# The second-to-last attention step's probability transpose, moved onto the block-transpose and DRAM-scratch path across all five engine queues

A Trainium2 kernel in raw Bass, reviewed for correctness before it was run.

## The reference

~~~python
import numpy as np
import jax
import jax.numpy as jnp
def _softmax(x, axis=-1):
    return jax.nn.softmax(x, axis=axis)
def _gelu(x):
    return jax.nn.gelu(x, approximate=True)
def _silu(x):
    return jax.nn.silu(x)
def _sigmoid(x):
    return jax.nn.sigmoid(x)
def _layernorm(x, axis=-1, eps=1e-05):
    m = jnp.mean(x, axis=axis, keepdims=True)
    v = jnp.var(x, axis=axis, keepdims=True)
    return (x - m) / jnp.sqrt(v + eps)
def _scatter_add(tgt, idx, src, axis=0):
    return tgt.at[idx].add(src)
def _segment_sum(src, seg, n):
    return jax.ops.segment_sum(src, seg, n)
kernel_name = 'mk_xattn_seq_d1_seqx_r4_bcb896'
def setup_inputs(seed: int=0):
    np.random.seed(seed)
    _w = jnp.asarray
    def _rec_inputs():
        import jax
        import jax.numpy as jnp
        _rk = jax.random.key(seed)
        x = -0.0009896 + 1 * jax.random.normal(jax.random.fold_in(_rk, 1), (8, 256, 256), jnp.float32)
        _lenS = 256 - jax.random.randint(jax.random.fold_in(_rk, 7), (8,), 0, max(1, 256 // 4) + 1, jnp.int32)
        _lenS2 = 256 - jax.random.randint(jax.random.fold_in(_rk, 8), (8,), 0, max(1, 256 // 4) + 1, jnp.int32)
        _ctx_768P = jax.random.normal(jax.random.fold_in(_rk, 11), (8, 16, 192), jnp.float32)
        _ctx_768c = jax.random.dirichlet(jax.random.fold_in(_rk, 511), 0.3 * jnp.ones((16,), jnp.float32), (8, 256))
        _ctx_768t = jnp.einsum('bsk,bkd->bsd', _ctx_768c, _ctx_768P)
        _ctx_768t = _ctx_768t * jax.lax.rsqrt(jnp.mean(jnp.square(_ctx_768t)) + 1e-12) * 0.953939
        ctx_768 = 0.00095986 + 0.999812 * (_ctx_768t + 0.3 * jax.random.normal(jax.random.fold_in(_rk, 611), (8, 256, 192), jnp.float32))
        _validS = jnp.arange(256)[None, :] < _lenS[:, None]
        _validS2 = jnp.arange(256)[None, :] < _lenS2[:, None]
        _causal = jnp.tril(jnp.ones((256, 256), dtype=bool))
        mask_BxS2_if1 = jnp.where(jnp.ones((8, 256), dtype=bool), 1, 0).astype(jnp.int32)
        return (x, ctx_768, mask_BxS2_if1)
    x, ctx_768, mask_BxS2_if1 = _rec_inputs()
    def _L0_xattn_setup():
        import jax, jax.numpy as jnp
        import numpy as np
        import math
        H = 8
        D = 256
        D_I = 256
        D_L = 192
        EPS = 1e-05
        key = jax.random.key(seed)
        ks = jax.random.split(key, 8)
        B, NQ, NK = (8, 196, 128)
        img_embed = jax.random.normal(ks[0], (B, NQ, D_I), dtype=jnp.float32)
        sent_embed = jax.random.normal(ks[1], (B, NK, D_L), dtype=jnp.float32)
        atten_mask = jnp.ones((B, NK), dtype=jnp.int32)
        Wq = jax.random.normal(ks[2], (D_I, H * D), dtype=jnp.float32) * (1.0 / math.sqrt(D_I))
        Wk = jax.random.normal(ks[3], (D_L, H * D), dtype=jnp.float32) * (1.0 / math.sqrt(D_L))
        Wv = jax.random.normal(ks[4], (D_L, H * D), dtype=jnp.float32) * (1.0 / math.sqrt(D_L))
        Wo = jax.random.normal(ks[5], (H * D, D_I), dtype=jnp.float32) * (1.0 / math.sqrt(H * D))
        gamma = jnp.ones((D_I,), dtype=jnp.float32)
        beta = jnp.zeros((D_I,), dtype=jnp.float32)
        return {'img_embed': img_embed, 'sent_embed': sent_embed, 'atten_mask': atten_mask, 'Wq': Wq, 'Wk': Wk, 'Wv': Wv, 'Wo': Wo, 'gamma': gamma, 'beta': beta}
    _L0_xattn_all = _L0_xattn_setup()
    _L0_xattn_in = {k: v for k, v in _L0_xattn_all.items() if k in ('Wq', 'Wk', 'Wv', 'Wo', 'gamma', 'beta')}
    del _L0_xattn_all
    return {'x': x, 'ctx_768': ctx_768, 'mask_BxS2_if1': mask_BxS2_if1, 'L0_xattn_Wq': _L0_xattn_in['Wq'], 'L0_xattn_Wk': _L0_xattn_in['Wk'], 'L0_xattn_Wv': _L0_xattn_in['Wv'], 'L0_xattn_Wo': _L0_xattn_in['Wo'], 'L0_xattn_gamma': _L0_xattn_in['gamma'], 'L0_xattn_beta': _L0_xattn_in['beta']}
def reference(x, ctx_768, mask_BxS2_if1, L0_xattn_Wq, L0_xattn_Wk, L0_xattn_Wv, L0_xattn_Wo, L0_xattn_gamma, L0_xattn_beta):
    import jax
    import jax.numpy as jnp
    def _L0_xattn_ref(img_embed, sent_embed, atten_mask, Wq, Wk, Wv, Wo, gamma, beta):
        import jax, jax.numpy as jnp
        import numpy as np
        import math
        H = 8
        D = 256
        D_I = 256
        D_L = 192
        EPS = 1e-05
        B = img_embed.shape[0]
        Q = (img_embed @ Wq).reshape(B, -1, H, D).transpose(0, 2, 1, 3)
        K = (sent_embed @ Wk).reshape(B, -1, H, D).transpose(0, 2, 1, 3)
        V = (sent_embed @ Wv).reshape(B, -1, H, D).transpose(0, 2, 1, 3)
        score = jnp.einsum('bhqd,bhkd->bhqk', Q, K) / math.sqrt(D)
        mask = (atten_mask != 0)[:, None, None, :]
        score = jnp.where(mask, score, -jnp.inf)
        attn = jax.nn.softmax(score, axis=-1)
        ctx = jnp.einsum('bhqk,bhkd->bqhd', attn, V).reshape(B, -1, H * D)
        out = ctx @ Wo + img_embed
        mu = jnp.mean(out, axis=-1, keepdims=True)
        var = jnp.var(out, axis=-1, keepdims=True)
        return (out - mu) * jax.lax.rsqrt(var + EPS) * gamma + beta
    x = _L0_xattn_ref(x, ctx_768, mask_BxS2_if1, L0_xattn_Wq, L0_xattn_Wk, L0_xattn_Wv, L0_xattn_Wo, L0_xattn_gamma, L0_xattn_beta)
    return x
_drawn_inputs = setup_inputs
def setup_inputs(seed=0):
    import zlib
    import numpy as np
    out = dict(_drawn_inputs(seed))
    spreads = {'L0_xattn_gamma': (1.0, 0.2), 'L0_xattn_beta': (0.0, 0.1)}
    factors = {}
    for name, (base, spread) in spreads.items():
        noise = np.random.default_rng([zlib.crc32(name.encode()), seed]).standard_normal(out[name].shape)
        drawn = base * np.exp(spread * noise) if base else spread * noise
        out[name] = jnp.asarray(drawn.astype(out[name].dtype))
    for name, factor in factors.items():
        out[name] = (out[name] * factor).astype(out[name].dtype)
    return out
~~~

## The kernel before

This version passed the check below.

Parts that the change does not touch are left out, as marked.

~~~python
from contextlib import ExitStack
import numpy as np
import concourse.bass as bass
from concourse import mybir
F32 = mybir.dt.float32
F32R = mybir.dt.float32r
I32 = mybir.dt.int32
ALU = mybir.AluOpType
ACT = mybir.ActivationFunctionType
P = 128
B = 8
S = 256
KV = 256
H = 8
D = 256
DI = 256
DL = 192
EPS = 1e-5
SCALE = 1.0 / D ** 0.5
UP = DL - P
PAIRS = H // 2
STEPS = B * PAIRS
QT = S // P
KT = KV // P
IT = DI // P
DT = D // P
PW = 2 * P + 2 * UP
MASKED = -3.0e38
WARMING = 4
LAG = 3
OUT_LAG = LAG + 1
SQ = 32
SQUARES = KV // SQ
ROWS = P // SQ
EARLY = 5
def attention_kernel(nc, xT, x, ctxT, ctx, mask, wqT, wkT, wvT, wo, gamma, beta, out, scratch):
    es = ExitStack()
    with es:
        def sb(name, shape, dt=F32):
            return es.enter_context(nc.sbuf_tensor(name, shape, dt))
        def bank(name, shape):
            return es.enter_context(nc.psum_tensor(name, shape, F32))
        def sem(name):
            return es.enter_context(nc.semaphore(name))
# ... lines 45 to 115 left out
        def places(name, t):
            if not (isinstance(t, int) and t == STEPS - 2):
                return {"tL": (tL_bank, tL_hi[:], tL_lo[:]),
                        "tU": (tU_bank, tU_hi[:], tU_lo[:])}[name]
# ... lines 120 to 134 left out
        out_stored = sem("out_stored")
        constants = sem("constants")
        zeros_made = sem("zeros_made")
        A_product = sem("A_product")
# ... lines 139 to 161 left out
        pT_in = [sem(f"pT_in{n}") for n in range(2)]
        pT_done = sem("pT_done")
        pT_hi_done = sem("pT_hi_done")
        pT_split = sem("pT_split")
        t_product = sem("t_product")
        t_hi_done = sem("t_hi_done")
# ... lines 168 to 185 left out
        def _(sp):
# ... lines 187 to 231 left out
            def load_residual(b):
                sp.wait_ge(out_bank_read, b + 1)
                load_x_res(b)
            def carry_squares(t, j, raw_free=True):
                sp.wait_ge(squares_done, 2 * t + 2)
                sp.dma_start(scratch[j].rearrange("i c k jj r -> (i c) (k jj r)"),
                             squares[:].rearrange("p s n r -> p (s n r)")).then_inc(squares_stored, 16)
                sp.wait_ge(squares_stored, 16 * t + 16)
                if raw_free:
                    sp.wait_ge(pT_split, 2 * (t - 2) + 2)
                for jj in range(ROWS):
                    sp.dma_start(pT_raw[j % 2][SQ * jj:SQ * (jj + 1)].rearrange("c k i n r -> c k i (n r)"),
                                 scratch[j][:, :, :, jj, :].rearrange("i c k r -> c k i r")).then_inc(pT_in[j % 2], 16)
            load_ahead(1)
            carry_squares(0, 0, raw_free=False)
            carry_squares(1, 1, raw_free=False)
            carry_squares(2, 2)
            carry_squares(3, 3)
            load_ctx_ahead(1)
            carry_squares(4, 0)
            with sp.Fori(1, B - 1) as b:
                load_ahead(b + 1)
                carry_squares(PAIRS * b + 1, 1)
                carry_squares(PAIRS * b + 2, 2)
                carry_squares(PAIRS * b + 3, 3)
                load_ctx_ahead(b + 1)
                load_residual(b)
                carry_squares(PAIRS * b + 4, 0)
                store_out(b - 1)
            carry_squares(STEPS - 3, 1)
            load_residual(B - 1)
            store_out(B - 2)
            for q in range(QT):
                sp.wait_ge(y_out_done, QT * (B - 1) + 1 + q)
                sp.dma_start(out[B - 1][:, q, :], y_last[:, q, :]).then_inc(out_stored, 16)
            sp.wait_ge(out_stored, 16 * (B + QT))
        @block.tensor
        def _(pe):
            def split_products(into, pairs, first=True, last=True, shared=False):
                for n, (stationary, moving) in enumerate(pairs):
                    ins = nc.tensor.matmul(into, stationary, moving, start=first and n == 0,
                                           stop=last and n == len(pairs) - 1, skip_group_check=shared)
                return ins
            def fold_A(h):
                if h < 2:
                    pe.wait_ge(q_head_in[h], 32)
                elif h % 2 == 0:
                    pe.wait_ge(q_weights_in[h // 2], 32)
                if h >= len(fold_banks):
                    pe.wait_ge(A_split, 2 * (h - len(fold_banks)) + 2)
                dst = fold_banks[h % len(fold_banks)][:].rearrange("p a c -> p (a c)")
                for i in range(IT):
                    for d in range(DT):
                        ins = nc.tensor.matmul(dst[:, i * DL:(i + 1) * DL],
                                               wq_raw[:, h * DT + d, i * P:(i + 1) * P],
                                               wk_raw[:, h * DT + d, :], start=d == 0, stop=d == DT - 1)
                ins.then_inc(A_product, 1)
            def fold_C(j):
                pe.wait_ge(o_weights_in[j], 32)
                if j == 0:
                    pe.wait_ge(A_split, 2 * H)
                if j >= 2:
                    pe.wait_ge(C_split, 2 * (PAIRS - 1 - j) + 2)
                lower, upper = fold_C_banks(j)
                for hh in range(2):
# ... lines 297 to 308 left out
            def query_products(t, j, b):
                if j == 0:
                    pe.wait_ge(xT_split, b + 1)
                col = j * PW
                def tile(into, at):
# ... lines 314 to 317 left out
                    return split_products(into, pairs)
                tile(gU_bank[:, 0, :], col + 2 * P).then_inc(g_product, 1)
                tile(gL_bank[:, 0, :], col)
                tile(gL_bank[:, 1, :], col + P).then_inc(g_product, 1)
            def scores(t, j, b, heads=(0, 1)):
                L_hi, L_lo, U = g_tiles(t)
                if j == 0:
                    pe.wait_ge(ctxT_split, b + 1)
                for hh in heads:
                    if hh == 0:
                        pe.wait_ge(g_hi_done, 3 * t + 3)
                        pe.wait_ge(g_split, 3 * t + 2)
                    for q in range(QT):
                        rows = slice(q * P, (q + 1) * P)
                        hi, lo, up = L_hi[:, hh, rows], L_lo[:, hh, rows], U[:, hh, rows]
                        split_products(score_bank[hh][:, q, :],
                                       [(up, ctxT_hi[:, 1, :]), (up, ctxT_lo[:, 1, :]),
                                        (hi, ctxT_hi[:, 0, :]), (hi, ctxT_lo[:, 0, :])], last=False)
                        if hh == 0 and q == 0:
                            pe.wait_ge(g_split, 3 * t + 3)
                        ins = split_products(score_bank[hh][:, q, :], [(lo, ctxT_hi[:, 0, :])], first=False)
                    ins.then_inc(scores_done, 1)
            def transposes(t):
                for hh in range(2):
                    pe.wait_ge(probs_done, 2 * t + 1 + hh)
                    if t == STEPS - 1:
                        pe.wait_ge(pT_split, 2 * t - 1 + hh)
                    for k in range(KT):
                        for q in range(QT):
                            ins = nc.tensor.transpose(pT_banks[hh][:, k, q * P:(q + 1) * P],
                                                      probs[t % 2][:, hh * QT + q, k * P:(k + 1) * P],
                                                      ident[:])
                    ins.then_inc(pT_done, 1)
            def context_products(t, j, b):
                if j == 0:
                    pe.wait_ge(C_split, 2 * (PAIRS - 1))
                    pe.wait_ge(ctx_split, 2 * b + 2)
                hi, lo, tL, tU = pT_hi[j % 2], pT_lo[j % 2], places("tL", t)[0], places("tU", t)[0]
                def halves(into, stationary, moving, first=False, last=False):
                    if isinstance(t, int) and t == 0:
                        return split_products(into[:], [(stationary, moving)], first=first, last=last)
                    for hh in range(2):
                        ins = split_products(into[:, hh, :], [(stationary, moving[:, hh, :])],
                                             first=first and hh == 0, last=last, shared=True)
                    return ins
                pe.wait_ge(pT_hi_done, 2 * t + 2)
                if isinstance(t, int) and t == STEPS - 1:
                    for k in range(KT):
                        halves(tU, ctxU[:, k, :], hi[:, k], first=k == 0)
                    pe.wait_ge(pT_split, 2 * t + 2)
                    for k in range(KT):
                        upper = halves(tU, ctxU[:, k, :], lo[:, k], last=k == KT - 1)
                    upper.then_inc(t_product, 1)
                    for k in range(KT):
                        halves(tL, ctxL_hi[:, k, :], hi[:, k], first=k == 0)
                        halves(tL, ctxL_lo[:, k, :], hi[:, k])
                        lower = halves(tL, ctxL_hi[:, k, :], lo[:, k], last=k == KT - 1)
                    lower.then_inc(t_product, 1)
                    return
                for k in range(KT):
                    halves(tL, ctxL_hi[:, k, :], hi[:, k], first=k == 0)
                    halves(tL, ctxL_lo[:, k, :], hi[:, k])
                if isinstance(t, int) and STEPS - 4 <= t < STEPS - 2:
                    pe.wait_ge(tU_summed, 2 * t)
                for k in range(KT):
                    halves(tU, ctxU[:, k, :], hi[:, k], first=k == 0)
                by_squares = not (isinstance(t, int) and t >= STEPS - 2)
                for k in range(KT):
                    pe.wait_ge(pT_split, 2 * t + (k + 1 if by_squares else 2))
                    end = k == KT - 1
                    lower = halves(tL, ctxL_hi[:, k, :], lo[:, k], last=end)
                    if end:
                        lower.then_inc(t_product, 1)
                    upper = halves(tU, ctxU[:, k, :], lo[:, k], last=end)
                upper.then_inc(t_product, 1)
            def output_lower(t, j, b, q):
                _, L_hi, L_lo = places("tL", t)
                own = isinstance(t, int) and t >= STEPS - PAIRS
                if j == 0 and q == (1 if own else 0):
                    pe.wait_ge(out_bank_read, b + 1)
                if j == 0:
                    pe.wait_ge(C_split, 2 * PAIRS)
                pe.wait_ge(t_split, 2 * t + 1)
                rows = slice(q * P, (q + 1) * P)
                pairs = []
                for hh in range(2):
                    hi, lo, h = L_hi[:, hh, rows], L_lo[:, hh, rows], 2 * j + hh
                    pairs += [(hi, CL_hi[:, h]), (hi, CL_lo[:, h]), (lo, CL_hi[:, h])]
                split_products(output(t, q), pairs, first=j == 0 and (q == 0 or own), last=False, shared=True)
            def output_upper(t, j, q):
                _, U_hi, U_lo = places("tU", t)
                pe.wait_ge(t_split, 2 * t + 2)
                rows = slice(q * P, (q + 1) * P)
                hi, lo = U_hi[:, rows], U_lo[:, rows]
# ... lines 412 to 423 left out
            def step(t, j, b, folds=()):
# ... lines 425 to 427 left out
                query_products(t + 1, ja, ba)
                if not (isinstance(t, int) and t < OUT_LAG):
                    output_products(t - OUT_LAG, j, b - 1)
                for pair in folds:
                    fold_C(pair)
                if not (isinstance(t, int) and t < LAG):
                    context_products(t - LAG, jb, bb)
            pe.wait_ge(zeros_made, 1)
            for _ in range(WARMING):
                nc.tensor.matmul(score_bank[0][:, 0, :], zeros[:, 0:P], zeros[:], start=True, stop=True)
            for h in range(H - 2):
                fold_A(h)
            pe.wait_ge(A_split, 4)
            query_products(0, 0, 0)
            for h in range(H - 2, H):
                fold_A(h)
            for t in range(PAIRS):
                step(t, t, 0, folds=[t])
            for t in range(PAIRS, PAIRS + 2):
                step(t, t % PAIRS, t // PAIRS)
            with pe.Fori(1, B - 1) as b:
                step(PAIRS * b + 2, 2, b)
                step(PAIRS * b + 3, 3, b)
                step(PAIRS * b + 4, 0, b + 1)
                step(PAIRS * b + 5, 1, b + 1)
            step(STEPS - 2, 2, B - 1)
            scores(STEPS - 1, 3, B - 1)
            output_lowers(STEPS - 5, 3, B - 2)
            context_products(STEPS - 4, 0, B - 1)
            output_uppers(STEPS - 5, 3)
            pe.wait_ge(constants, 3)
            transposes(STEPS - 2)
            output_lowers(STEPS - 4, 0, B - 1)
            context_products(STEPS - 3, 1, B - 1)
            output_uppers(STEPS - 4, 0)
            transposes(STEPS - 1)
            output_lowers(STEPS - 3, 1, B - 1)
            context_products(STEPS - 2, 2, B - 1)
            output_uppers(STEPS - 3, 1)
            context_products(STEPS - 1, 3, B - 1)
            output_products(STEPS - 2, 2, B - 1)
            for q in range(QT):
                output_lower(STEPS - 1, 3, B - 1, q)
                output_upper(STEPS - 1, 3, q).then_inc(out_product, 1)
        @block.scalar
        def _(act):
            def hi_part(dst, src):
                return nc.scalar.activation(dst, src, ACT.Copy)
            def A_hi_part(h):
                act.wait_ge(A_product, h + 1)
                src = fold_banks[h % len(fold_banks)][:].rearrange("p a c -> p (a c)")[:, 0:IT * DL] \
                    .rearrange("p (i f) -> p i f", i=IT)
                low = (h // 2) * PW + (h % 2) * P
                up = (h // 2) * PW + 2 * P + (h % 2) * UP
                hi_part(A_hi[:, :, low:low + P], src[:, :, 0:P]).then_inc(A_hi_done, 1)
                hi_part(A_hi[:, :, up:up + UP], src[:, :, P:DL]).then_inc(A_hi_done, 1)
            def C_hi_part(j):
                lower, upper = fold_C_banks(j)
                act.wait_ge(C_product, 2 * j + 1)
                hi_part(CL_hi[:, 2 * j:2 * j + 2, :], lower[:]).then_inc(C_hi_done, 1)
                act.wait_ge(C_product, 2 * j + 2)
                hi_part(CU_hi[:, j, :], upper[:, 0, :]).then_inc(C_hi_done, 1)
            def ctxT_hi_part(b):
                act.wait_ge(ctxT_in, 16 * b + 16)
                hi_part(ctxT_hi[:], ctxT_raw[:]).then_inc(ctxT_hi_done, 1)
            def gU_hi_part(t):
                act.wait_ge(g_product, 2 * t + 1)
                U = g_tiles(t)[2]
                hi_part(U[0:UP, 0, :], gU_bank[0:UP, 0, :]).then_inc(g_hi_done, 1)
                hi_part(U[UP:P, 1, :], gU_bank[UP:P, 0, :]).then_inc(g_hi_done, 1)
            def gL_hi_part(t):
                act.wait_ge(g_product, 2 * t + 2)
                hi_part(g_tiles(t)[0], gL_bank[:]).then_inc(g_hi_done, 1)
            def exponentials(t, j, heads=(0, 1)):
                if not (isinstance(t, int) and t < 2):
                    act.wait_ge(squares_done, 2 * (t - 1))
                for n in [QT * hh + q for hh in heads for q in range(QT)]:
                    act.wait_ge(max_done, 4 * t + 1 + n)
                    nc.scalar.activation(probs[j % 2][:, n, :], neg_scores[:, n, :], ACT.Exp,
                                         bias=neg_max[:, n:n + 1], scale=-1.0,
                                         accum_out=row_sum[:, n:n + 1]).then_inc(exp_done, 1)
            def xT_hi_part(b):
                act.wait_ge(xT_in, 16 * b + 16)
                hi_part(xT_hi[:], xT_raw[:]).then_inc(xT_hi_done, 1)
            def pT_hi_part(t, j):
                if isinstance(t, int) and t >= STEPS - 2:
                    for hh in range(2):
                        act.wait_ge(pT_done, 2 * (t - STEPS + 2) + 1 + hh)
                        hi_part(pT_hi[j % 2][:, :, hh, :], pT_banks[hh][:]).then_inc(pT_hi_done, 1)
                    return
                act.wait_ge(pT_in[j % 2], 16 * ROWS // 2 * (t - j % 2) + 16 * ROWS)
                for k in range(KT):
                    hi_part(pT_hi[j % 2][:, k].rearrange("p hh (q i r) -> p (hh q) i r", q=QT, i=ROWS),
                            pT_raw[j % 2][:, k].rearrange("p i n r -> p n i r")).then_inc(pT_hi_done, 1)
            def ctx_hi_part(b):
                act.wait_ge(ctx_in, 16 * b + 16)
                lower, upper = ctx_raw[:, :, 0:P], ctx_raw[:, :, P:DL]
                hi_part(ctxL_hi[:], lower).then_inc(ctx_hi_done, 1)
                hi_part(ctxU[:, :, 0:UP], upper).then_inc(ctx_hi_done, 1)
            def tL_hi_part(t, nth=1):
                act.wait_ge(t_product, 2 * t + nth)
                L_bank, L_hi, _ = places("tL", t)
                hi_part(L_hi, L_bank[:]).then_inc(t_hi_done, 1)
            def tU_move(t, nth=2):
                act.wait_ge(t_product, 2 * t + nth)
                U_bank = places("tU", t)[0]
                nc.scalar.activation(tU_moved[0:UP, :], U_bank[UP:P, 0, :], ACT.Copy).then_inc(tU_share_moved, 1)
                nc.scalar.activation(tU_moved[UP:P, :], U_bank[0:UP, 1, :], ACT.Copy).then_inc(tU_share_moved, 1)
            def t_hi_part(t):
                tL_hi_part(t)
                tU_move(t)
            def tU_hi_part(t):
                act.wait_ge(tU_summed, 2 * t + 2)
                if isinstance(t, int) and STEPS - 4 <= t < STEPS - 2:
                    act.wait_ge(out_product, t)
                hi_part(places("tU", t)[1], tU[:]).then_inc(t_hi_done, 1)
            def step(t, j, b, folds=()):
                before = not (isinstance(t, int) and t < OUT_LAG)
                if before:
                    t_hi_part(t - OUT_LAG)
                if j == PAIRS - 1 and not (isinstance(t, int) and t < PAIRS):
                    ctx_hi_part(b)
                exponentials(t, j, heads=[0])
# ... lines 551 to 556 left out
                gL_hi_part(t + 1)
                if j == 2 and not (isinstance(b, int) and b == B - 1):
                    xT_hi_part(b + 1)
                if isinstance(t, int) and t == 1:
                    ctx_hi_part(b)
                if not (isinstance(t, int) and t < LAG - 1):
                    pT_hi_part(t - LAG + 1, (j - LAG + 1) % PAIRS)
                for pair in folds:
                    C_hi_part(pair)
            for h in range(2):
                tiles = slice(h * DT, (h + 1) * DT)
                act.dma_start(wq_raw[:, tiles], wqT[:, tiles]).then_inc(q_head_in[h], 16)
            A_hi_part(0)
            A_hi_part(1)
# ... lines 571 to 580 left out
            for t in range(PAIRS, PAIRS + 2):
                step(t, t % PAIRS, t // PAIRS)
            with act.Fori(1, B - 1) as b:
                step(PAIRS * b + 2, 2, b)
                step(PAIRS * b + 3, 3, b)
# ... lines 586 to 606 left out
        def _(dve):
# ... lines 608 to 632 left out
            def gU_lo_part(t, hh):
                dve.wait_ge(g_hi_done, 3 * t + 1 + hh)
                own, other = (slice(0, UP), slice(UP, P))[::1 if hh == 0 else -1]
                U = g_tiles(t)[2]
# ... lines 637 to 642 left out
                for hh in heads:
                    dve.wait_ge(mask_ready, b + 1)
                    dve.wait_ge(scores_done, 2 * t + 1 + hh)
                    waited()
                    for q in range(QT):
                        n = hh * QT + q
                        nc.vector.tensor_tensor_reduce(
                            out=neg_scores[:, n, :], in0=score_bank[hh][:, q, :], in1=mask_bias[:],
                            scale=-SCALE, scalar=3.0e38, op0=ALU.add, op1=ALU.min,
                            accum_out=neg_max[:, n:n + 1]).then_inc(max_done, 1)
            def inverse_sum(t, hh):
                if isinstance(t, int) and t == STEPS - 1:
                    dve.wait_ge(probs_done, 2 * t - 1 + hh)
                dve.wait_ge(exp_done, 4 * t + QT * (hh + 1))
                nc.vector.reciprocal(inv_sum[:, QT * hh:QT * hh + QT],
                                     row_sum[:, QT * hh:QT * hh + QT]).then_inc(inv_done, 1)
            def transpose_squares(t, j, hh):
                if hh == 0 and not (isinstance(t, int) and t == 0):
                    dve.wait_ge(squares_stored, 16 * t)
                dve.wait_ge(probs_done, 2 * t + 1 + hh)
                rows = slice(QT * hh, QT * hh + QT)
                nc.vector.transpose(squares[:, :, rows, :].rearrange("p s n c -> p n s c"),
                                    probs[j % 2][:, rows, :].rearrange("p n (s c) -> p n s c", c=SQ)) \
                    .then_inc(squares_done, 1)
            def pT_lo_part(t):
                if t == STEPS - 2:
                    dve.wait_ge(pT_split, 2 * t)
                for hh in range(2):
                    dve.wait_ge(pT_hi_done, 2 * t + 1 + hh)
                    lo_part(pT_lo[t % 2][:, :, hh, :], pT_banks[hh][:], pT_hi[t % 2][:, :, hh, :]).then_inc(pT_split, 1)
            def t_lo_part_lower(t):
                dve.wait_ge(t_hi_done, 2 * t + 1)
                L_bank, L_hi, L_lo = places("tL", t)
                lo_part(L_lo, L_bank[:], L_hi).then_inc(t_split, 1)
            def tU_sum(t):
                if isinstance(t, int) and t >= STEPS - 4:
                    dve.wait_ge(t_split, 2 * t)
                dve.wait_ge(tU_share_moved, 2 * t + 2)
                for hh, part in enumerate((slice(0, UP), slice(UP, P))):
                    nc.vector.tensor_tensor(tU[part, :], places("tU", t)[0][part, hh, :], tU_moved[part, :],
                                            ALU.add).then_inc(tU_summed, 1)
            def t_lo_part_upper(t):
                dve.wait_ge(t_hi_done, 2 * t + 2)
                _, U_hi, U_lo = places("tU", t)
                lo_part(U_lo, tU[:], U_hi).then_inc(t_split, 1)
            def add_residual(b):
                dve.wait_ge(x_res_in, 16 * b + 16)
                dve.wait_ge(out_product, PAIRS * b + PAIRS)
                dve.wait_ge(out_stored, 16 * b + 16)
                nc.vector.tensor_tensor(y[:], out_bank[:], x_res[:], ALU.add).then_inc(out_bank_read, 1)
            def statistics(b):
                dve.wait_ge(out_bank_read, b + 2)
                for q in range(QT):
                    nc.vector.bn_stats(stats[:, q, :], y[:, q, :]).then_inc(stats_done, 1)
                for q in range(QT):
                    dve.wait_ge(stats_done, QT * b + q + 1)
                    waited()
                    nc.vector.bn_aggr(mean_var[:, q, :], stats[:, q, :]).then_inc(mean_done, 1)
            def centre_tile(rows, q):
                nc.vector.scalar_tensor_tensor(
                    rows[:, q, :], rows[:, q, :], mean_var[:, q, 0:1], gamma_sb[:],
                    ALU.subtract, ALU.mult).then_inc(y_scaled_done, 1)
            def normalise_tile(b, q, rows):
                dve.wait_ge(y_scaled_done, QT * b + q + 1)
                nc.vector.scalar_tensor_tensor(
                    rows[:, q, :], rows[:, q, :], rstd[:, q:q + 1], beta_sb[:],
                    ALU.mult, ALU.add).then_inc(y_out_done, 1)
            def centre(b):
                for q in range(QT):
                    if q == 0:
                        dve.wait_ge(mean_done, QT * b + QT)
                    centre_tile(y, q)
            def normalise(b):
                dve.wait_ge(rstd_done, b + 1)
                for q in range(QT):
                    normalise_tile(b, q, y)
            def step(t, j, b, ends=None, folds=()):
                before = not (isinstance(t, int) and t < OUT_LAG)
                by_squares = not (isinstance(t, int) and t >= STEPS - 2)
                if before:
                    t_lo_part_lower(t - OUT_LAG)
                maxima(t, b, heads=[0])
                if before:
                    tU_sum(t - OUT_LAG)
                inverse_sum(t, 0)
                maxima(t, b, heads=[1])
                if before:
                    t_lo_part_upper(t - OUT_LAG)
                if j == 2 and not (isinstance(b, int) and b == B - 1):
                    lower_mask(b + 1)
                inverse_sum(t, 1)
                if j == 3:
                    finish_mask(b + 1)
                if by_squares:
                    transpose_squares(t, j, 0)
                gU_lo_part(t + 1, 0)
                gU_lo_part(t + 1, 1)
                gL_lo_part(t + 1)
                if by_squares:
                    transpose_squares(t, j, 1)
                if ends is not None and j == 0:
                    centre(ends)
                if ends is not None and j == 1:
                    normalise(ends)
                if ends is not None and j == 3:
                    add_residual(ends)
                    statistics(ends)
# ... lines 750 to 758 left out
                A_lo_part(h)
            lower_mask(0)
            finish_mask(0)
            for t in range(PAIRS):
                step(t, t, 0, folds=[t])
            dve.wait_ge(affine_in, 32)
            for t in range(PAIRS, PAIRS + 2):
                step(t, t % PAIRS, t // PAIRS)
            with dve.Fori(1, B - 1) as b:
                step(PAIRS * b + 2, 2, b)
                step(PAIRS * b + 3, 3, b, ends=b - 1)
                step(PAIRS * b + 4, 0, b + 1, ends=b - 1)
                step(PAIRS * b + 5, 1, b + 1, ends=b - 1)
            step(STEPS - 2, 2, B - 1)
            t_lo_part_lower(STEPS - 5)
            maxima(STEPS - 1, B - 1, heads=[0])
            tU_sum(STEPS - 5)
            inverse_sum(STEPS - 1, 0)
            maxima(STEPS - 1, B - 1, heads=[1])
            t_lo_part_upper(STEPS - 5)
            inverse_sum(STEPS - 1, 1)
            t_lo_part_lower(STEPS - 4)
            add_residual(B - 2)
            tU_sum(STEPS - 4)
            t_lo_part_upper(STEPS - 4)
            pT_lo_part(STEPS - 2)
            t_lo_part_lower(STEPS - 3)
            tU_sum(STEPS - 3)
            statistics(B - 2)
            t_lo_part_upper(STEPS - 3)
            pT_lo_part(STEPS - 1)
            centre(B - 2)
            t_lo_part_lower(STEPS - 2)
            tU_sum(STEPS - 2)
            t_lo_part_upper(STEPS - 2)
            tU_sum(STEPS - 1)
            t_lo_part_lower(STEPS - 1)
            t_lo_part_upper(STEPS - 1)
            normalise(B - 2)
            for q in range(QT):
                dve.wait_ge(out_product, STEPS + q)
                if q == 0:
                    dve.wait_ge(x_res_in, 16 * B)
                nc.vector.tensor_tensor(y_last[:, q, :], output(STEPS - 1, q), x_res[:, q, :], ALU.add) \
                    .then_inc(out_bank_read, 1)
                dve.wait_ge(out_bank_read, B + 1 + q)
                nc.vector.bn_stats(stats[:, q, :], y_last[:, q, :]).then_inc(stats_done, 1)
                dve.wait_ge(stats_done, QT * (B - 1) + 1 + q)
                nc.vector.bn_aggr(mean_var[:, q, :], stats[:, q, :]).then_inc(mean_done, 1)
                dve.wait_ge(mean_done, QT * (B - 1) + 1 + q)
                centre_tile(y_last, q)
# ... lines 810 to 813 left out
        def _(pool):
            nc.gpsimd.memset(zeros[:], 0.0).then_inc(zeros_made, 1)
            nc.gpsimd.memset(ident[:], 0.0).then_inc(constants, 1)
            nc.gpsimd.memset(eps_col[:], EPS)
            nc.gpsimd.memset(power_col[:], -0.5).then_inc(constants, 1)
            pool.wait_ge(constants, 2)
            nc.gpsimd.affine_select(out=ident[:], in_=ident[:], compare_op=ALU.not_equal, fill=1.0, base=0,
                                    pattern=[[-1, P]], channel_multiplier=1).then_inc(constants, 1)
            def normalise_probs(t, j, heads=(0, 1)):
                for hh in heads:
# ... lines 824 to 835 left out
            def xT_lo_part(b):
                pool.wait_ge(xT_hi_done, b + 1)
                lo_part(xT_lo[:], xT_raw[:], xT_hi[:]).then_inc(xT_split, 1)
            def pT_lo_part(t, j):
                for k in range(KT):
                    pool.wait_ge(pT_hi_done, 2 * t + 1 + k)
                    nc.gpsimd.tensor_tensor(
                        pT_lo[j % 2][:, k].rearrange("p hh (q i r) -> p (hh q) i r", q=QT, i=ROWS),
                        pT_raw[j % 2][:, k].rearrange("p i n r -> p n i r"),
                        pT_hi[j % 2][:, k].rearrange("p hh (q i r) -> p (hh q) i r", q=QT, i=ROWS).bitcast(F32),
                        ALU.subtract).then_inc(pT_split, 1)
            def ctx_lo_part(b):
                pool.wait_ge(ctx_hi_done, 2 * b + 2)
# ... lines 849 to 854 left out
            def step(t, j, b, ends=None):
                if ends is not None:
                    deviation(ends)
                if j == PAIRS - 1 and not (isinstance(t, int) and t < PAIRS):
                    ctx_lo_part(b)
                normalise_probs(t, j)
                if isinstance(t, int) and t == 1:
                    ctx_lo_part(b)
                if j == PAIRS - 1 and not (isinstance(b, int) and b == B - 1):
                    ctxT_lo_part(b + 1)
                if j == 2 and not (isinstance(b, int) and b == B - 1):
                    xT_lo_part(b + 1)
                if not (isinstance(t, int) and t < LAG - 1):
                    pT_lo_part(t - LAG + 1, (j - LAG + 1) % PAIRS)
            xT_lo_part(0)
            ctxT_lo_part(0)
            for t in range(PAIRS + 2):
                step(t, t % PAIRS, t // PAIRS)
            with pool.Fori(1, B - 1) as b:
                step(PAIRS * b + 2, 2, b)
                step(PAIRS * b + 3, 3, b)
                step(PAIRS * b + 4, 0, b + 1, ends=b - 1)
                step(PAIRS * b + 5, 1, b + 1)
            step(STEPS - 2, 2, B - 1)
            ctx_lo_part(B - 1)
            normalise_probs(STEPS - 1, 3, heads=[0])
            pT_lo_part(STEPS - 3, 1)
            normalise_probs(STEPS - 1, 3, heads=[1])
            deviation(B - 2)
            for q in range(QT):
                col = slice(q, q + 1)
                pool.wait_ge(mean_done, QT * (B - 1) + 1 + q)
                nc.gpsimd.tensor_tensor(var_eps[:, col], mean_var[:, q, 1:2], eps_col[:, col], ALU.add) \
                    .then_inc(var_eps_done, 1)
                pool.wait_ge(var_eps_done, B + q)
                nc.gpsimd.tensor_tensor(rstd[:, col], var_eps[:, col], power_col[:, col], ALU.pow) \
                    .then_inc(rstd_done, 1)
def kernel(x, ctx_768, mask_BxS2_if1, L0_xattn_Wq, L0_xattn_Wk, L0_xattn_Wv, L0_xattn_Wo, L0_xattn_gamma,
           L0_xattn_beta):
    import concourse.bacc as bacc
    from concourse.bass_utils import run_bass_kernel_spmd
    def tiles(a):
        *lead, rows, cols = a.shape
        return np.ascontiguousarray(np.moveaxis(a.reshape(*lead, rows // P, P, cols), -3, -2))
    x, ctx, mask = np.asarray(x), np.asarray(ctx_768), np.asarray(mask_BxS2_if1)
    wq, wk, wv, wo = (np.asarray(w) for w in (L0_xattn_Wq, L0_xattn_Wk, L0_xattn_Wv, L0_xattn_Wo))
    ctxT = ctx.transpose(0, 2, 1)
    arrays = {
        "xT": tiles(x.transpose(0, 2, 1)),
        "x": tiles(x),
        "ctxT": tiles(np.concatenate([ctxT, ctxT[:, P:]], axis=1)),
        "ctx": tiles(ctx),
        "mask": np.ascontiguousarray(mask),
        "wqT": tiles(wq.T),
# ... lines 909 to 916 left out
    args = [nc.dram_tensor(name, a.shape, mybir.dt.from_np(a.dtype), kind="ExternalInput").ap()
            for name, a in inputs.items()]
    out = nc.dram_tensor("out", (B, P, QT, DI), F32, kind="ExternalOutput").ap()
    scratch = nc.dram_tensor("scratch", (PAIRS, ROWS, SQ, KT, ROWS, 2 * QT * SQ), F32, kind="Internal").ap()
# ... lines 921 to 925 left out
~~~

## The change

Steps 30 and 31 of the 32 used to transpose their probabilities on the tensor engine into PSUM. Now only step 31 does. Step 30 follows the route of every earlier step: 32x32 block transposes on the vector engine, a store to `scratch`, a reload into `pT_raw`, the high part on the scalar engine and the low part on the Pool engine. This takes one group of transposes out of the tensor queue's tail and two PSUM subtractions out of the vector queue's tail.

~~~diff
--- before.py
+++ after.py
@@ -258,8 +258,9 @@
                 load_residual(b)
                 carry_squares(PAIRS * b + 4, 0)
                 store_out(b - 1)
             carry_squares(STEPS - 3, 1)
+            carry_squares(STEPS - 2, 2)
             load_residual(B - 1)
             store_out(B - 2)
             for q in range(QT):
                 sp.wait_ge(y_out_done, QT * (B - 1) + 1 + q)
@@ -339,10 +340,8 @@
                     ins.then_inc(scores_done, 1)
             def transposes(t):
                 for hh in range(2):
                     pe.wait_ge(probs_done, 2 * t + 1 + hh)
-                    if t == STEPS - 1:
-                        pe.wait_ge(pT_split, 2 * t - 1 + hh)
                     for k in range(KT):
                         for q in range(QT):
                             ins = nc.tensor.transpose(pT_banks[hh][:, k, q * P:(q + 1) * P],
                                                       probs[t % 2][:, hh * QT + q, k * P:(k + 1) * P],
@@ -380,9 +379,9 @@
                 if isinstance(t, int) and STEPS - 4 <= t < STEPS - 2:
                     pe.wait_ge(tU_summed, 2 * t)
                 for k in range(KT):
                     halves(tU, ctxU[:, k, :], hi[:, k], first=k == 0)
-                by_squares = not (isinstance(t, int) and t >= STEPS - 2)
+                by_squares = not (isinstance(t, int) and t == STEPS - 1)
                 for k in range(KT):
                     pe.wait_ge(pT_split, 2 * t + (k + 1 if by_squares else 2))
                     end = k == KT - 1
                     lower = halves(tL, ctxL_hi[:, k, :], lo[:, k], last=end)
@@ -454,13 +453,12 @@
             scores(STEPS - 1, 3, B - 1)
             output_lowers(STEPS - 5, 3, B - 2)
             context_products(STEPS - 4, 0, B - 1)
             output_uppers(STEPS - 5, 3)
-            pe.wait_ge(constants, 3)
-            transposes(STEPS - 2)
             output_lowers(STEPS - 4, 0, B - 1)
             context_products(STEPS - 3, 1, B - 1)
             output_uppers(STEPS - 4, 0)
+            pe.wait_ge(constants, 3)
             transposes(STEPS - 1)
             output_lowers(STEPS - 3, 1, B - 1)
             context_products(STEPS - 2, 2, B - 1)
             output_uppers(STEPS - 3, 1)
@@ -509,11 +507,11 @@
             def xT_hi_part(b):
                 act.wait_ge(xT_in, 16 * b + 16)
                 hi_part(xT_hi[:], xT_raw[:]).then_inc(xT_hi_done, 1)
             def pT_hi_part(t, j):
-                if isinstance(t, int) and t >= STEPS - 2:
+                if isinstance(t, int) and t == STEPS - 1:
                     for hh in range(2):
-                        act.wait_ge(pT_done, 2 * (t - STEPS + 2) + 1 + hh)
+                        act.wait_ge(pT_done, 1 + hh)
                         hi_part(pT_hi[j % 2][:, :, hh, :], pT_banks[hh][:]).then_inc(pT_hi_done, 1)
                     return
                 act.wait_ge(pT_in[j % 2], 16 * ROWS // 2 * (t - j % 2) + 16 * ROWS)
                 for k in range(KT):
@@ -664,10 +662,9 @@
                 nc.vector.transpose(squares[:, :, rows, :].rearrange("p s n c -> p n s c"),
                                     probs[j % 2][:, rows, :].rearrange("p n (s c) -> p n s c", c=SQ)) \
                     .then_inc(squares_done, 1)
             def pT_lo_part(t):
-                if t == STEPS - 2:
-                    dve.wait_ge(pT_split, 2 * t)
+                dve.wait_ge(pT_split, 2 * t)
                 for hh in range(2):
                     dve.wait_ge(pT_hi_done, 2 * t + 1 + hh)
                     lo_part(pT_lo[t % 2][:, :, hh, :], pT_banks[hh][:], pT_hi[t % 2][:, :, hh, :]).then_inc(pT_split, 1)
             def t_lo_part_lower(t):
@@ -717,9 +714,9 @@
                 for q in range(QT):
                     normalise_tile(b, q, y)
             def step(t, j, b, ends=None, folds=()):
                 before = not (isinstance(t, int) and t < OUT_LAG)
-                by_squares = not (isinstance(t, int) and t >= STEPS - 2)
+                by_squares = not (isinstance(t, int) and t == STEPS - 1)
                 if before:
                     t_lo_part_lower(t - OUT_LAG)
                 maxima(t, b, heads=[0])
                 if before:
@@ -780,9 +777,8 @@
             t_lo_part_lower(STEPS - 4)
             add_residual(B - 2)
             tU_sum(STEPS - 4)
             t_lo_part_upper(STEPS - 4)
-            pT_lo_part(STEPS - 2)
             t_lo_part_lower(STEPS - 3)
             tU_sum(STEPS - 3)
             statistics(B - 2)
             t_lo_part_upper(STEPS - 3)
@@ -879,8 +875,9 @@
             ctx_lo_part(B - 1)
             normalise_probs(STEPS - 1, 3, heads=[0])
             pT_lo_part(STEPS - 3, 1)
             normalise_probs(STEPS - 1, 3, heads=[1])
+            pT_lo_part(STEPS - 2, 2)
             deviation(B - 2)
             for q in range(QT):
                 col = slice(q, q + 1)
                 pool.wait_ge(mean_done, QT * (B - 1) + 1 + q)
~~~

## The check

The check is the build for the chip, then a run in the instruction-level simulator with its race detector on. The run must end, and the outputs must be finite and agree with the reference within bounds. The ways it can end:

A. it passes
B. a data race: two accesses to the same memory (SBUF, PSUM or DRAM) that nothing orders, a PSUM bank conflict among them
C. a semaphore race: a wait that different increments can meet, or an increment or clear that is not ordered with a wait and can change what the wait sees
D. deadlock or hang: instructions wait on each other for ever, whether the build finds the cycle, the simulator stops, or the run times out
E. NaN or inf turns up in an output or on the way
F. wrong values: finite, but they differ from the reference by more than the check allows
G. a read of memory that was never written or still holds another tile's data, or an access out of bounds
H. the build refuses the kernel: no space, an operand or instruction that the hardware rules do not allow, or a check of the builder such as low-precision accumulation
I. the chip stops the program with an error

## The review, before the run

With `STEPS = 32`, the step that moves is t=30, j=2, and t=31 stays on PE transposes.

**Counts.**
- `squares_done`: DVE `step(STEPS - 2, ...)` now has `by_squares` true. Steps 0..30 give 62, and `carry_squares(30, 2)` waits for 2*30+2 = 62.
- `squares_stored`: `transpose_squares(30)` waits for 480, which is carries 0..29. The carry itself then waits for 496.
- `pT_in[0]`: sixteen even steps at 4*16 each give 1024. `pT_hi_part(30, 2)` waits for 32*30+64 = 1024.
- `pT_hi_done`: ACT alone adds two per step. Pool waits for 61 and 62, and PE waits for 62.
- `pT_split`: Pool raises it to 62. DVE's `pT_lo_part(31)` first does `dve.wait_ge(pT_split, 2 * t)`, also 62, then raises it to 64. The two engines' increments are therefore ordered. PE waits for 61 and 62 at t=30 and for 64 at t=31.
- `pT_done`: only `transposes(31)` increments it, to 1 and 2, matching `act.wait_ge(pT_done, 1 + hh)`.

**Buffers reused.**
- `squares`: rewritten only after carry 29's store.
- `pT_raw[0]`: last read at t=28 by ACT and Pool. The carry waits for `pT_split` >= 58, and Pool's low part follows ACT's high part, so both reads are over.
- `scratch[2]`: last read for t=26. Carry 29 already waited for `pT_split` >= 56, which covers t=27.
- `probs[0]`: DVE reads it after `probs_done` 61 and 62, and step 31 writes `probs[1]`. `exponentials(31)` waits for `squares_done` 60, so step 29's reads of that half are over.
- `pT_banks`: only step 31 uses them as transpose outputs now, so the removed `pT_split` wait has no earlier transpose to protect. Earlier scores or g contents are closed too. `scores(31)` waits for the last `g_split`. `output_uppers(27)` waits for a `t_split` that DVE signals after both `maxima(31)` calls.
- `pT_hi[1]` and `pT_lo[1]` at t=31: `transposes(31)` stays behind `context_products(29)` on PE, so `pT_done` covers the overwrite.
- `context_products(30)`: its special `places` banks are still written after `transposes(31)`, as before.

**Least trusted place.** `pT_hi[0]` and `pT_lo[0]` at t=30 overwrite what `context_products(28)` reads. Formerly `pT_done` implied that product was finished, because `transposes(30)` followed it on PE. Now `pT_in[0]` implies only that Pool finished the t=28 split. The protection must be ACT's own order: `t_hi_part(28)`, which waits for `t_product` 58, must precede `pT_hi_part(30)`.

The ACT tail is not shown. The steady loop has exactly this order, with `t_hi_part(t - OUT_LAG)` first and `pT_hi_part(t - LAG + 1)` late in the step. The old DVE tail also ran `t_lo_part_lower(28)` and `tU_sum(28)` before `pT_lo_part(30)`. Pool's overwrite of `pT_lo[0]` inherits the order through `pT_hi_done`.

**Deadlock.**
- SP carry 30 needs DVE step 30 and Pool's `pT_lo_part(28)`, both issued in step 30. It needs nothing from `load_residual(B - 1)` or `store_out(B - 2)`, which now sit behind it.
- Pool places `pT_lo_part(30)` after both heads of `normalise_probs(31)`, so `transposes(31)` can proceed. `deviation(6)` comes later, and only `normalise(6)` needs it.
- DVE `pT_lo_part(31)` waits on Pool, which waits on ACT and then SP. No edge returns to a later DVE instruction.
- `add_residual(6)` needs `out_stored` 112 and `out_product` 28, and neither depends on carry 30.

**Layout and numerics.** The `(q i r)` view fills the same `pT_hi`/`pT_lo` layout as steps 0..29, and `halves` reads it the same way. Key order against `ctxL_hi` and `ctxU` is unchanged. `ident` is still guarded by `pe.wait_ge(constants, 3)` before its first use. No shape, dtype or instruction form is new.

Chances: A 0.88, B 0.05, C 0.01, D 0.025, E 0.003, F 0.015, G 0.007, H 0.008, I 0.002.

Forecast: A

## The result

The version passed the check. It also gave the right result on a Trainium2 chip.

## An earlier try

An earlier version of this change failed with a semaphore race:

~~~text
SemaphoreRace: DVE (I-2625) increments semaphore 146:pT_split from 62 to 63 and is not ordered after PE (I-1425)'s wait for it >= 61, which can be met by Pool (I-2866) (incremented it to 61) and also by this update: on hardware the wait may pass after either.
~~~

From that version to this one:

~~~diff
--- before.py
+++ after.py
@@ -657,18 +657,19 @@
             def transpose_squares(t, j, hh):
                 if hh == 0 and not (isinstance(t, int) and t == 0):
                     dve.wait_ge(squares_stored, 16 * t)
                 dve.wait_ge(probs_done, 2 * t + 1 + hh)
                 rows = slice(QT * hh, QT * hh + QT)
                 nc.vector.transpose(squares[:, :, rows, :].rearrange("p s n c -> p n s c"),
                                     probs[j % 2][:, rows, :].rearrange("p n (s c) -> p n s c", c=SQ)) \
                     .then_inc(squares_done, 1)
             def pT_lo_part(t):
+                dve.wait_ge(pT_split, 2 * t)
                 for hh in range(2):
                     dve.wait_ge(pT_hi_done, 2 * t + 1 + hh)
                     lo_part(pT_lo[t % 2][:, :, hh, :], pT_banks[hh][:], pT_hi[t % 2][:, :, hh, :]).then_inc(pT_split, 1)
             def t_lo_part_lower(t):
                 dve.wait_ge(t_hi_done, 2 * t + 1)
                 L_bank, L_hi, L_lo = places("tL", t)
                 lo_part(L_lo, L_bank[:], L_hi).then_inc(t_split, 1)
             def tU_sum(t):
                 if isinstance(t, int) and t >= STEPS - 4:
~~~

## Which parts matter

Each of these was run through the same check:

- the change without its part at lines 458 to 463 (from `pe.wait_ge(constants, 3)`) of the kernel before: failed with a data race ("PsumBankConflict: PSUM bank conflict (core 0): Activation READ(gL_bank) and the earlier PE WRITE(gL_bank) both use PSUM bank 4, partitions 0-31, and nothing orders them: the earlier instruction is PE instruction #2408 and engine Activation is only synchronized with PE instructions through #2398. Two engines may not access one 2048-byte PSUM bank within the same 32-partition quadrant at the same time, reads included and whether or not their bytes overlap (here partitions 0-127 on PE and 0-127 on Activation): the bank is one single-ported RAM per partition")
- the change without its part at lines 513 to 515 (from `if isinstance(t, int) and t >= STEPS - 2:`) of the kernel before: deadlocked ("DeadlockException: Deadlock detected! / simulate(): machine quiescent with 29 timeline(s) still parked — deadlock: /   core 0 I-1379: parked on DeviceAcquire { device: Engine { engine: PE, component: WAIT_STAGE }, role: OTHER, parts: DeviceParts { mask: 65535, mode: 0 } }")
- the change without its part at lines 668 to 721 (from `if t == STEPS - 2:`) of the kernel before: deadlocked ("DeadlockException: Deadlock detected! / simulate(): machine quiescent with 29 timeline(s) still parked — deadlock: /   core 0 I-1379: parked on DeviceAcquire { device: Engine { engine: PE, component: WAIT_STAGE }, role: OTHER, parts: DeviceParts { mask: 65535, mode: 0 } }")

## Why

The step that moves is t=30 of `STEPS = 32`. Its safety rests on five queues agreeing about which engine supplies each count.

**`pT_split`, the place an earlier try got wrong.** Pool's `pT_lo_part(STEPS - 2, 2)` raises the semaphore to 61 and 62. DVE's `pT_lo_part(31)` raises it to 63 and 64. PE's `context_products(30)` waits for 61 and then 62.

DVE's other wait, `dve.wait_ge(pT_hi_done, 2 * t + 1 + hh)`, orders it behind ACT's high parts, not behind Pool's low parts for t=30. The earlier try had no more than that. The tool reported that PE's wait for >= 61 could be met by Pool "and also by this update". PE could then have read `pT_lo[0]` before Pool had written it.

`dve.wait_ge(pT_split, 2 * t)` is 62 at t=31. Only Pool's increments for t=30 can complete that count, so neither DVE increment can stand in for them. The kernel before had the line under `if t == STEPS - 2:`, because that was where the writer changed from Pool to DVE. The changeover moved by one step and the wait moved with it.

**`pT_done` and the PSUM banks.** Only `transposes(31)` now raises `pT_done`, to 1 and 2, matching `act.wait_ge(pT_done, 1 + hh)`.

With the PE tail left as it was, `transposes(STEPS - 2)` still runs and supplies 1 and 2 itself. ACT's waits for t=31 then pass on the previous step's transposes, while `transposes(31)` may still be writing. The run failed with a PSUM bank conflict between an ACT read and a PE write of `gL_bank`. That fits `gL_bank` being one of `pT_banks`, whose definition is left out.

With the ACT part left out, the opposite happens. The old branch makes ACT wait for 1 and 2 at t=30, and later for `2 * (31 - 32 + 2) + 1 = 3` at t=31. On PE, `transposes(31)` is the last transpose group and stops at 2. That wait for 3 can never be met. The run deadlocked. Its text is the same as that of the run without the DVE part, where ACT cannot pass `pT_hi_part(30, 2)`, so ACT may already have stuck at t=30, waiting for a `transposes(31)` that PE had not reached.

**`squares_done`.** DVE's `step(STEPS - 2, ...)` must call `transpose_squares`, which takes the count to 62. SP's `carry_squares(30, 2)` waits for 62, and ACT's `pT_hi_part(30, 2)` waits behind it for `pT_in[0]` >= 1024.

With the DVE part left out, DVE goes through step 30 without a block transpose and has none later, so the count stays at 60. SP never loads, and ACT never gets its data. That run deadlocked too.

**Reused buffers.** Carry 30 reloads `pT_raw[0]` after `sp.wait_ge(pT_split, 2 * (t - 2) + 2)`, which is 58. It stores to `scratch[2]` after carry 28 waited for 54, which covers t=26. `squares` is rewritten after `dve.wait_ge(squares_stored, 16 * t)`, which is 480.

`pT_hi[0]` is overwritten for t=30 while `context_products(28)` is its last reader. The cover is, by inference, ACT waiting for `t_product` 57 or 58 first, in its own queue.

**Not settled.** ACT's tail order is left out, so only the pass speaks for that last cover. The deadlock texts name a parked PE instruction and no semaphore, so the stuck waits above come from counting, and another wait may have stuck first. The SP, Pool, `transposes`, `context_products` and DVE-tail parts were each not run without.

## On a chip

The version also gave the right result on a Trainium2 chip, but the report does not say how many runs that was, and a right result alone does not prove an order. That each order holds whatever the timing rests on the waits in the code and on the race detector's pass. For the four reload DMAs that share `pT_in[0]`, the Trainium skill's page "DMA: Bandwidth & Descriptors" says that only the full count means all data has landed, and `pT_hi_part` waits for the full total of every load issued on it so far.

## The review in hindsight

The forecast was right. The deciding step was the `pT_split` count. The review saw that Pool ends at 62, that DVE's `pT_lo_part(31)` "first does `dve.wait_ge(pT_split, 2 * t)`, also 62", and concluded that "the two engines' increments are therefore ordered". The earlier try shows that this line separates a pass from a semaphore race. The review did not name the wait at risk, PE's for 61, though it listed it.

The `pT_done` line was also well counted: "only `transposes(31)` increments it, to 1 and 2". Two of the runs with a part left out break exactly that match, one by supplying the counts too early and one by asking for more than PE gives.

The place it trusted least, `pT_hi[0]` against `context_products(28)`, rests on ACT's tail, which is left out. It said so, and argued from the steady loop and the old DVE order. That was a fair inference, and none of the runs with a part left out tests it.

## What to carry to other kernels

When a step moves between two paths that share a counting semaphore, find where the incrementing engine changes hands. The new engine's first increment must be ordered after the old engine's full count, or after every wait that it could otherwise meet in the old engine's place, and the wait that does this must move with the boundary. Recount every absolute wait value on both sides of the move: a leftover producer or a leftover wait value that is too low can let a wait pass too early, and a value that is too high or a missing producer can hang. Being ordered behind a common ancestor, as DVE was behind ACT here, does not order two engines' increments against each other.
